# Moving the per-token sum of expert results from VectorE to accumulating gather DMAs, with new accumulators, semaphores and output stores

A Trainium2 kernel in raw Bass, reviewed for correctness before it was run.

## The reference

~~~python
import numpy as np
import jax
import jax.numpy as jnp
def _softmax(x, axis=-1):
    return jax.nn.softmax(x, axis=axis)
def _gelu(x):
    return jax.nn.gelu(x, approximate=True)
def _silu(x):
    return jax.nn.silu(x)
def _sigmoid(x):
    return jax.nn.sigmoid(x)
def _layernorm(x, axis=-1, eps=1e-05):
    m = jnp.mean(x, axis=axis, keepdims=True)
    v = jnp.var(x, axis=axis, keepdims=True)
    return (x - m) / jnp.sqrt(v + eps)
def _scatter_add(tgt, idx, src, axis=0):
    return tgt.at[idx].add(src)
def _segment_sum(src, seg, n):
    return jax.ops.segment_sum(src, seg, n)
kernel_name = 'mk_prb_d1_jaxref_r4_4ffff2'
def setup_inputs(seed: int=0):
    np.random.seed(seed)
    _w = jnp.asarray
    def _L0_attn_setup():
        import jax, jax.numpy as jnp
        import numpy as np
        B_SZ, T, D_MODEL, N_STATE = (4, 1024, 256, 64)
        D_FF = (int(8 / 3 * D_MODEL) + 7) // 8 * 8
        EPS = 1e-06
        def _rmsnorm(x, w):
            rms = jnp.sqrt(jnp.mean(x * x, axis=-1, keepdims=True) + EPS)
            return x / rms * w
        key = jax.random.key(seed)
        ks = jax.random.split(key, 8)
        return {'x': jax.random.normal(ks[0], (B_SZ, T, D_MODEL), dtype=jnp.float32), 'log_lambda': jax.random.normal(ks[1], (N_STATE,), dtype=jnp.float32) * 0.5 + 3.0, 'B_w': jax.random.normal(ks[2], (N_STATE, D_MODEL), dtype=jnp.float32) / np.sqrt(D_MODEL), 'C_w': jax.random.normal(ks[3], (D_MODEL, N_STATE), dtype=jnp.float32) / np.sqrt(N_STATE), 'D_skip': jnp.zeros((D_MODEL,), dtype=jnp.float32), 'ssm_norm_w': jnp.ones((D_MODEL,), dtype=jnp.float32), 'ffn_norm_w': jnp.ones((D_MODEL,), dtype=jnp.float32), 'w1': jax.random.normal(ks[4], (D_FF, D_MODEL), dtype=jnp.float32) / np.sqrt(D_MODEL), 'w2': jax.random.normal(ks[5], (D_MODEL, D_FF), dtype=jnp.float32) / np.sqrt(D_FF), 'w3': jax.random.normal(ks[6], (D_FF, D_MODEL), dtype=jnp.float32) / np.sqrt(D_MODEL)}
    _L0_attn_in = _L0_attn_setup()
    def _L0_ffn_setup():
        import jax, jax.numpy as jnp
        import numpy as np
        E = 32
        H = 256
        I = 128
        G = 8
        TKG = 4
        TOPK = 8
        NSH = 2
        SCALE = 2.5
        key = jax.random.key(seed)
        ks = jax.random.split(key, 10)
        s = 0.02
        return {'hidden_states': jax.random.normal(ks[0], (2, 256, H), jnp.float32), 'gate_w': jax.random.normal(ks[1], (E, H), jnp.float32) * s, 'gate_bias': jax.random.normal(ks[2], (E,), jnp.float32) * s, 'w_gate': jax.random.normal(ks[3], (E, I, H), jnp.float32) * s, 'w_up': jax.random.normal(ks[4], (E, I, H), jnp.float32) * s, 'w_down': jax.random.normal(ks[5], (E, H, I), jnp.float32) * s, 'sh_gate': jax.random.normal(ks[6], (I * NSH, H), jnp.float32) * s, 'sh_up': jax.random.normal(ks[7], (I * NSH, H), jnp.float32) * s, 'sh_down': jax.random.normal(ks[8], (H, I * NSH), jnp.float32) * s}
    _L0_ffn_in = _L0_ffn_setup()
    _d = {'L0_attn_x': _L0_attn_in['x'], 'L0_attn_log_lambda': _L0_attn_in['log_lambda'], 'L0_attn_B_w': _L0_attn_in['B_w'], 'L0_attn_C_w': _L0_attn_in['C_w'], 'L0_attn_D_skip': _L0_attn_in['D_skip'], 'L0_attn_ssm_norm_w': _L0_attn_in['ssm_norm_w'], 'L0_attn_ffn_norm_w': _L0_attn_in['ffn_norm_w'], 'L0_attn_w1': _L0_attn_in['w1'], 'L0_attn_w2': _L0_attn_in['w2'], 'L0_attn_w3': _L0_attn_in['w3'], 'L0_ffn_gate_w': _L0_ffn_in['gate_w'], 'L0_ffn_gate_bias': _L0_ffn_in['gate_bias'], 'L0_ffn_w_gate': _L0_ffn_in['w_gate'], 'L0_ffn_w_up': _L0_ffn_in['w_up'], 'L0_ffn_w_down': _L0_ffn_in['w_down'], 'L0_ffn_sh_gate': _L0_ffn_in['sh_gate'], 'L0_ffn_sh_up': _L0_ffn_in['sh_up'], 'L0_ffn_sh_down': _L0_ffn_in['sh_down']}
    _x0 = _d['L0_attn_x']
    _d['L0_attn_x'] = jax.random.normal(jax.random.fold_in(jax.random.key(seed), 1), (16, 512, 256), dtype=_x0.dtype)
    del _x0
    return _d
def reference(L0_attn_x, L0_attn_log_lambda, L0_attn_B_w, L0_attn_C_w, L0_attn_D_skip, L0_attn_ssm_norm_w, L0_attn_ffn_norm_w, L0_attn_w1, L0_attn_w2, L0_attn_w3, L0_ffn_gate_w, L0_ffn_gate_bias, L0_ffn_w_gate, L0_ffn_w_up, L0_ffn_w_down, L0_ffn_sh_gate, L0_ffn_sh_up, L0_ffn_sh_down):
    def _L0_attn_ref(x, log_lambda, B_w, C_w, D_skip, ssm_norm_w, ffn_norm_w, w1, w2, w3):
        import jax, jax.numpy as jnp
        import numpy as np
        B_SZ, T, D_MODEL, N_STATE = (4, 1024, 256, 64)
        D_FF = (int(8 / 3 * D_MODEL) + 7) // 8 * 8
        EPS = 1e-06
        def _rmsnorm(x, w):
            rms = jnp.sqrt(jnp.mean(x * x, axis=-1, keepdims=True) + EPS)
            return x / rms * w
        u = _rmsnorm(x, ssm_norm_w)
        lam = jax.nn.sigmoid(log_lambda)
        Bu = jnp.einsum('btd,nd->btn', u, B_w)
        def step(h, bu_t):
            h = lam * h + bu_t
            return (h, h)
        h0 = jnp.zeros((x.shape[0], log_lambda.shape[0]), dtype=x.dtype)
        _, hs = jax.lax.scan(step, h0, jnp.swapaxes(Bu, 0, 1))
        hs = jnp.swapaxes(hs, 0, 1)
        y = jnp.einsum('btn,dn->btd', hs, C_w) + D_skip * u
        x = x + y
        z = _rmsnorm(x, ffn_norm_w)
        gate = jax.nn.silu(jnp.einsum('btd,fd->btf', z, w1))
        val = jnp.einsum('btd,fd->btf', z, w3)
        ffn = jnp.einsum('btf,df->btd', gate * val, w2)
        return x + ffn
    def _L0_ffn_ref(hidden_states, gate_w, gate_bias, w_gate, w_up, w_down, sh_gate, sh_up, sh_down):
        import jax, jax.numpy as jnp
        import numpy as np
        E = 32
        H = 256
        I = 128
        G = 8
        TKG = 4
        TOPK = 8
        NSH = 2
        SCALE = 2.5
        B, S, Hd = hidden_states.shape
        h = hidden_states.reshape(-1, Hd)
        logits = h.astype(jnp.float32) @ gate_w.T
        scores = jax.nn.sigmoid(logits)
        sc = scores + gate_bias
        grp = sc.reshape(-1, G, E // G)
        group_scores = jax.lax.top_k(grp, 2)[0].sum(-1)
        gidx = jax.lax.top_k(group_scores, TKG)[1]
        gmask = jnp.sum(jax.nn.one_hot(gidx, G, dtype=sc.dtype), axis=1)
        smask = jnp.repeat(gmask, E // G, axis=1)
        masked = jnp.where(smask > 0, sc, jnp.zeros_like(sc))
        tki = jax.lax.top_k(masked, TOPK)[1]
        tkw = jnp.take_along_axis(scores, tki, axis=1)
        tkw = tkw / (tkw.sum(-1, keepdims=True) + 1e-20)
        tkw = tkw * SCALE
        combine = (jax.nn.one_hot(tki, E, dtype=tkw.dtype) * tkw[..., None]).sum(1)
        g = jax.nn.silu(jnp.einsum('th,eih->tei', h, w_gate))
        u = jnp.einsum('th,eih->tei', h, w_up)
        routed = jnp.einsum('tei,ehi->th', g * u * combine[:, :, None], w_down)
        sg = jax.nn.silu(h @ sh_gate.T)
        shared = sg * (h @ sh_up.T) @ sh_down.T
        return (routed + shared).reshape(B, S, Hd)
    x = L0_attn_x
    xn = _layernorm(x, axis=-1)
    x = x + _L0_attn_ref(xn, L0_attn_log_lambda, L0_attn_B_w, L0_attn_C_w, L0_attn_D_skip, L0_attn_ssm_norm_w, L0_attn_ffn_norm_w, L0_attn_w1, L0_attn_w2, L0_attn_w3) + _L0_ffn_ref(xn, L0_ffn_gate_w, L0_ffn_gate_bias, L0_ffn_w_gate, L0_ffn_w_up, L0_ffn_w_down, L0_ffn_sh_gate, L0_ffn_sh_up, L0_ffn_sh_down)
    return x
_drawn_inputs = setup_inputs
def setup_inputs(seed=0):
    import zlib
    import numpy as np
    out = dict(_drawn_inputs(seed))
    spreads = {'L0_attn_D_skip': (0.0, 0.8),
     'L0_attn_ssm_norm_w': (1.0, 0.2),
     'L0_attn_ffn_norm_w': (1.0, 0.6)}
    factors = {'L0_ffn_gate_w': 8.0,
     'L0_ffn_gate_bias': 8.0,
     'L0_ffn_w_gate': 8.0,
     'L0_ffn_w_up': 8.0,
     'L0_ffn_w_down': 8.0,
     'L0_ffn_sh_gate': 8.0,
     'L0_ffn_sh_up': 8.0,
     'L0_ffn_sh_down': 8.0}
    for name, (base, spread) in spreads.items():
        noise = np.random.default_rng([zlib.crc32(name.encode()), seed]).standard_normal(out[name].shape)
        drawn = base * np.exp(spread * noise) if base else spread * noise
        out[name] = jnp.asarray(drawn.astype(out[name].dtype))
    for name, factor in factors.items():
        out[name] = (out[name] * factor).astype(out[name].dtype)
    return out
~~~

## The kernel before

This version passed the check below.

Parts that the change does not touch are left out, as marked.

~~~python
from contextlib import ExitStack
import concourse.bass as bass
from concourse import mybir
P = 128
F32 = mybir.dt.float32
BF16 = mybir.dt.bfloat16
U32 = mybir.dt.uint32
ALU = mybir.AluOpType
ACT = mybir.ActivationFunctionType
AX_X = mybir.AxisListType.X
ds = bass.ds
D = 256
DC = D // P
N_STATE = 64
D_FF = 688
FT = -(-D_FF // P)
E = 32
NG = 8
EG = E // NG
TOP_GROUPS = 4
K = 8
INNER = 128
SHARED = 256
ROUTE_SCALE = 2.5
LN_EPS = 1e-5
RMS_EPS = 1e-6
WEXP = 3 * D
ROW = D + E
GT = 4
G = GT * P
class Steps:
    def __init__(self, eng, sem):
        self.eng, self.sem, self.n = eng, sem, 0
    def done(self, ins):
        ins.then_inc(self.sem, 1)
        self.n += 1
    def wait(self):
        self.eng.wait_ge(self.sem, self.n)
def build(nc, x, log_lambda, BT, CT, D_skip, ssm_w, ssm_w_col, ffn_w_col, w13T, w2T, gateT, gate_bias, wexp,
          shguT, shdT, out):
    T = x.shape[0]
    NT = T // P
    GROUPS = T // G
    HALVES = 2
    HT = NT // HALVES
    HW = HT * E
    NTILE = HT * K + E
    PAIRS = NTILE // 2
    ALL = HALVES * PAIRS
    NSLOT = NTILE * P
    SPAN = NSLOT + E * P
    TE_C = -(-NTILE // P)
    RING = 4
    CH = FT + SHARED // P
    HALF = CH // 2
    FIRST = 9
    LATE = range(FIRST, GROUPS)
    QUARTER = HT // 4
    assert GROUPS == 16 and NT == 64 and CH == 8 and NTILE % 2 == 0
    sorted_rows = [nc.dram_tensor(f"sorted_rows{h_}", [SPAN, ROW], F32).ap() for h_ in range(HALVES)]
    results = [nc.dram_tensor(f"results{h_}", [NSLOT, D], F32).ap() for h_ in range(HALVES)]
    parts = nc.dram_tensor("parts", [T, D], F32).ap()
    te_dram = nc.dram_tensor("te_dram", [HALVES, 2, P * TE_C], U32).ap()
    with ExitStack() as ctx:
        def sb(name, shape, dt=F32):
            return ctx.enter_context(nc.sbuf_tensor(name, shape, dt))
        def sem(name):
            return ctx.enter_context(nc.semaphore(name))
        def sems(name, n):
            return [sem(f"{name}{j}") for j in range(n)]
        big = sb("big", [P, E * WEXP])
        AT_X = 11264
        AT_ROWS = AT_X + 4 * GT * D
        assert AT_ROWS + HT * ROW == E * WEXP
        xr = [big[:, AT_X + j * GT * D:AT_X + (j + 1) * GT * D].rearrange("p (t d) -> p t d", d=D) for j in range(4)]
        xe = sb("xe", [P, HT * ROW])
        rows_of = [big[:, AT_ROWS:].rearrange("p (t w) -> p t w", w=ROW), xe[:, :].rearrange("p (t w) -> p t w", w=ROW)]
        gathered_at = [xe[:, j * K * D:(j + 1) * K * D].rearrange("p (k d) -> p k d", d=D) for j in range(RING)]
        part_tile = [xe[:, (RING * K + j) * D:(RING * K + j + 1) * D] for j in range(RING)]
        w13 = sb("w13", [P, 2, DC, D_FF])
        w2 = sb("w2", [P, FT, D])
        shgu = sb("shgu", [P, 2, DC, SHARED])
        shd = sb("shd", [P, SHARED // P, D])
        bT = sb("bT", [P, DC, N_STATE])
        cT = sb("cT", [N_STATE, D])
        gT = sb("gT", [P, DC, E])
        skip_w = sb("skip_w", [P, D])
        ssmw_col = sb("ssmw_col", [P, DC])
        ffnw_col = sb("ffnw_col", [P, DC])
        bias_row = sb("bias_row", [P, E])
        loglam = sb("loglam", [N_STATE, 1])
        lam = sb("lam", [N_STATE, 1])
        lam_b = sb("lam_b", [N_STATE, G])
        ident = sb("ident", [P, P])
# ... lines 95 to 98 left out
        rms_eps = sb("rms_eps", [P, 1])
        slots = sb("slots", [P, NT, K], U32)
        te_row = sb("te_row", [1, 2 * HALVES * NTILE], U32)
        te_u = sb("te_u", [P, 2, TE_C], U32)
        bn6 = sb("bn6", [P, 2, GT, 6])
        mv = sb("mv", [P, NT, 2])
        rstd = sb("rstd", [P, NT])
        nmr = sb("nmr", [P, NT])
        rinv = sb("rinv", [P, NT])
        ssz = sb("ssz", [P, GT])
        rz = sb("rz", [P, GT])
        at = [0]
        def scratch(n):
            at[0] += n
            assert at[0] <= AT_X
            return big[:, at[0] - n:at[0]]
        logits = scratch(NT * E)
        scores = scratch(NT * E)
        sc, work, sel, table, wt = (scratch(HW) for _ in range(5))
        masked, slot_t, repl = table, table, work
        sel_et = scratch(HW // 2).bitcast(BF16)
        restart_et = scratch(256).bitcast(BF16)
        max8 = scratch(2 * 8 * K).rearrange("p (b t k) -> p b t k", b=2, k=K)
        top_slots = scratch(HT * K)
        ne, ntf, endt, base, nt_f, ones_e, full_f, full, unused_f, unused_i = (scratch(E) for _ in range(10))
        nt_u, full_u, unused_u = nt_f.bitcast(U32), full_f.bitcast(U32), unused_i.bitcast(U32)
        in_part = nt_f
        den = scratch(HT)
        te_cmp = scratch(TE_C * E).rearrange("p (c e) -> p c e", e=E)
        te_f = scratch(TE_C)
        tile_f = scratch(TE_C)
        tile_u = scratch(TE_C).bitcast(U32)
        pad_row = scratch(ROW)
        pad_starts = [scratch(E).bitcast(U32) for _ in range(HALVES)]
        ssmw_row = wt[:, 0:D]
        hi01, lo01, hi23, lo23 = (work[:, k * HT * NG:(k + 1) * HT * NG] for k in range(4))
        gs, rank, beats = (sel[:, k * HT * NG:(k + 1) * HT * NG] for k in range(3))
        gs_tg, rank_tg, beats_tg = (a.rearrange("p (t g) -> p t g", g=NG) for a in (gs, rank, beats))
        def te(a):
            return a.rearrange("p (t e) -> p t e", e=E)
        def scores_of(h):
            return te(scores)[:, h * HT:(h + 1) * HT, :]
        ARENA = 9472
        arena = sb("arena", [P, ARENA])
        at[0] = 0
        def take(n):
            at[0] += n
            assert at[0] <= ARENA
            return arena[:, at[0] - n:at[0]]
        xT = take(DC * G).rearrange("p (c n) -> p c n", c=DC)
        bu = take(GT * N_STATE).rearrange("p (t n) -> p t n", n=N_STATE)
# ... lines 150 to 154 left out
        HR = 3
        h = [take(G) for _ in range(HR)]
        gate = [take(G) for _ in range(2)]
        part_early = [take(GT * D).rearrange("p (t d) -> p t d", d=D) for _ in range(2)]
        assert at[0] == ARENA
        at[0] = at_zT
        a0_xT = [take(DC * G).rearrange("p (c n) -> p c n", c=DC) for _ in range(2)]
# ... lines 162 to 165 left out
        eg = [take(2 * P).rearrange("p (s n) -> p s n", n=P) for _ in range(2)]
        assert at[0] <= at_zT
        at[0] = at_zT
        ey = [take(2 * D).rearrange("p (s d) -> p s d", d=D) for _ in range(RING)]
# ... lines 170 to 173 left out
        ps = ctx.enter_context(nc.psum_tensor("ps", [P, 8, 512], F32))
        x_loaded = sems("x_loaded", 4)
        router_loaded = sem("router_loaded")
        consts_loaded = sem("consts_loaded")
# ... lines 178 to 202 left out
        starts_ready = sem("starts_ready")
        padded = sems("padded", HALVES)
        padded_by_pool = sem("padded_by_pool")
        routing_done = sem("routing_done")
        te_ready = sem("te_ready")
        te_stored = sems("te_stored", HALVES)
        te_loaded = sem("te_loaded")
        xn_ready = sem("xn_ready")
# ... lines 211 to 217 left out
        x1_ready = sem("x1_ready")
        x_used = sem("x_used")
        rms_z_ready = sem("rms_z_ready")
        z_ready = sem("z_ready")
# ... lines 222 to 226 left out
        down_done = sem("down_done")
        part_ready = sem("part_ready")
        part_stored = sems("part_stored", 2)
        scattered = [sems(f"scattered{h_}_", 4) for h_ in range(HALVES)]
        wexp_loaded = sem("wexp_loaded")
        rows_loaded = sems("rows_loaded", RING)
        rposed = sem("rposed")
        rT_ready = sem("rT_ready")
        wgu_ready = sem("wgu_ready")
        egu_ready = sem("egu_ready")
        eg_ready = sem("eg_ready")
        eh_ready = sem("eh_ready")
        ey_ready = sem("ey_ready")
        ey_act = sem("ey_act")
        ey_dve = sem("ey_dve")
        ey_stored = sems("ey_stored", RING)
        gathered = sems("gathered", RING)
        part_loaded = sems("part_loaded", RING)
        summed = sem("summed")
        out_stored = sems("out_stored", RING)
        block = ctx.enter_context(nc.Block())
        CONSTS = 13
        WEXP_LOADS = 1 + 1 + 4
        def f_rows(s):
            return P if s < CH - 1 else D_FF - (FT - 1) * P
        def group_rows(t, g):
            return t[g * G:(g + 1) * G, :].rearrange("(t p) d -> p t d", p=P)
        def xn_of(g):
            if g in LATE:
                return xn_late
            return rows_of[g // 8][:, g % 8 * GT:(g % 8 + 1) * GT, 0:D]
        def x_of(g):
            return xr[g % 4]
        def part_of(g):
            return part_late[g % 3] if g in LATE else part_early[g % 2]
        def pair_rows(of_halves, n):
            at_row = n % PAIRS * 2 * P
            return of_halves[n // PAIRS][at_row:at_row + 2 * P, :].rearrange("(s p) w -> p s w", p=P)
        def combine_after(n):
            return [i for i in range(HT) if PAIRS + 6 + i * 13 // 3 == n]
        def results_stored(eng, pairs):
            for q in range(RING):
                eng.wait_ge(ey_stored[q], 16 * len(range(q, pairs, RING)))
        def scattered_all(eng, half):
            for j in range(4):
                eng.wait_ge(scattered[half][j], 16 * K * QUARTER)
        @block.sync
        def _(sp):
            def load_x(n, g):
                sp.dma_start(xr[n % 4], group_rows(x, g)).then_inc(x_loaded[n % 4], 16)
            def load_x_a0(n):
                if n >= 4:
                    sp.wait_ge(a0_xn_dve, n - 3)
                    sp.wait_ge(a0_xn_act, n - 3)
                load_x(n, n % GROUPS)
            for n in range(8):
                load_x_a0(n)
            for dst, src in ((bT[:, :, :], BT), (ssmw_col[:, :], ssm_w_col),
# ... lines 285 to 293 left out
                sp.dma_start(dst, src).then_inc(consts_loaded, 16)
            for n in range(8, GROUPS + 4):
                load_x_a0(n)
            sp.wait_ge(routing_consts_made, 1)
            for half in range(HALVES):
                sp.dma_start(sorted_rows[half][HT * K * P:NSLOT, :]
                             .rearrange("(t p) w -> p t w", p=P),
                             pad_row.unsqueeze(1).to_broadcast([P, E, ROW])).then_inc(padded[half], 16)
# ... lines 302 to 307 left out
            def turn_tile_experts(half):
# ... lines 309 to 312 left out
                for k in range(2):
                    at_row = (k * HALVES + half) * NTILE
                    sp.dma_start(te_row[:, at_row:at_row + NTILE], te_dram[half, k:k + 1, 0:NTILE]
                                 ).then_inc(te_loaded, 16)
            def load_wexp(lo, hi):
                sp.dma_start(big[:, lo:hi], wexp[:, lo:hi]).then_inc(wexp_loaded, 16)
            def store_part(g):
                sp.wait_ge(part_ready, g + 1)
                sp.dma_start(group_rows(parts, g), part_of(g)).then_inc(part_stored[g % 2], 16)
            store_padding(0, range(E // 2))
            for g in range(FIRST - 1):
                if g + 4 < FIRST:
                    sp.wait_ge(x_used, g + 1)
                    load_x(g + 4, g + 4)
                store_part(g)
                if g == 1:
# ... lines 329 to 333 left out
                if g == 5:
                    sp.wait_ge(routing_done, 2)
                    sp.wait_ge(padded[0], 16 * (E // 2 + 1))
                    sp.wait_ge(padded_by_pool, 16 * (E // 2))
                    sp.wait_ge(padded[1], 16 * (E + 1))
                    load_wexp(0, AT_X)
            sp.wait_ge(x_used, FIRST)
            load_wexp(AT_X, AT_ROWS)
            sp.wait_ge(xposed, FIRST)
            for j in range(4):
                sp.wait_ge(scattered[0][j], 16 * K * QUARTER)
                load_wexp(AT_ROWS + j * QUARTER * ROW, AT_ROWS + (j + 1) * QUARTER * ROW)
            store_part(FIRST - 1)
            def load_rows(n):
                sp.dma_start(rows[n % RING], pair_rows(sorted_rows, n)).then_inc(rows_loaded[n % RING], 16)
            def load_part(i):
                if i >= RING:
                    sp.wait_ge(summed, i - RING + 1)
                sp.dma_start(part_tile[i % RING], parts[i * P:(i + 1) * P, :]).then_inc(part_loaded[i % RING], 16)
            def store_out(i):
                sp.wait_ge(summed, i + 1)
                sp.dma_start(out[i * P:(i + 1) * P, :], gathered_at[i % RING][:, 0, :]).then_inc(out_stored[i % RING], 16)
            sp.wait_ge(zposed, FIRST)
            sp.wait_ge(gu_ready, CH * (FIRST - 1) + 2)
            sp.wait_ge(rms_z_ready, FIRST)
            for n in range(RING):
                load_rows(n)
            for par in range(2):
                sp.wait_ge(part_stored[par], 16 * len(range(par, FIRST, 2)))
            for n in range(ALL):
                sp.wait_ge(ey_act, n + 1)
                sp.wait_ge(ey_dve, n + 1)
                sp.dma_start(pair_rows(results, n), ey[n % RING]).then_inc(ey_stored[n % RING], 16)
                if n + RING == PAIRS:
                    scattered_all(sp, 1)
                if n + RING < ALL:
                    load_rows(n + RING)
                for i in combine_after(n + 6):
                    load_part(i)
                for i in combine_after(n - 2):
                    store_out(i)
            assert not combine_after(ALL - 2) and not combine_after(ALL - 1)
            sp.wait_ge(wgu_ready, ALL)
            for g in range(FIRST, FIRST + 4):
                load_x(g, g)
            for i in range(HT, HT + GT):
                load_part(i)
            for g in LATE:
                for t in range(GT):
                    store_out((g - 1) * GT + t)
                    if t == 2 and g + 4 < GROUPS:
                        sp.wait_ge(x_used, g + 1)
                        load_x(g + 4, g + 4)
            for t in range(GT):
                store_out((GROUPS - 1) * GT + t)
            for q in range(RING):
                sp.wait_ge(out_stored[q], 16 * (NT // RING))
        @block.gpsimd
        def _(pool):
            step = Steps(pool, pool_step)
            step.done(nc.gpsimd.memset(ident[:, :], 0.0))
            step.done(nc.gpsimd.memset(before[:, :], 1.0))
            nc.gpsimd.memset(ones_bf[:, :], 1.0)
            nc.gpsimd.memset(zeros_bf[:, :], 0.0)
            nc.gpsimd.memset(ln_eps[:, :], LN_EPS)
            nc.gpsimd.memset(rms_eps[:, :], RMS_EPS)
            step.wait()
            nc.gpsimd.affine_select(out=ident[:, :], in_=ident[:, :], compare_op=ALU.not_equal, fill=1.0, base=0,
                                    pattern=[[-1, P]], channel_multiplier=1)
            nc.gpsimd.affine_select(out=before[:, :], in_=before[:, :], compare_op=ALU.is_gt, fill=0.0, base=0,
                                    pattern=[[1, P]], channel_multiplier=-1).then_inc(consts_made, 1)
            nc.gpsimd.memset(pad_row, 0.0)
# ... lines 406 to 408 left out
            step.wait()
            nc.gpsimd.memset(restart_et.rearrange("p (e t) -> p e t", t=HT)[:, :, 0:1], 0.0
                             ).then_inc(routing_consts_made, 1)
            pool.wait_ge(starts_ready, 1)
            pool.wait_ge(padded[0], 16)
            for e in range(E // 2, E):
                start = pool.value_load(pad_starts[0][0:1, e:e + 1], min_val=0, max_val=SPAN - P)
                pool.dma_start(sorted_rows[0][ds(start, P), :], pad_row).then_inc(padded_by_pool, 16)
            pool.wait_ge(padded_by_pool, 16 * (E // 2))
            pool.wait_ge(padded[0], 16 * (E // 2 + 1))
            for half in range(HALVES):
                if half:
                    pool.wait_ge(padded[1], 16 * (E + 1))
                pool.wait_ge(routing_done, half + 1)
                for t in range(HT):
                    for k in range(K):
                        pool.indirect_dma_start(
                            out=sorted_rows[half],
                            out_offset=bass.IndirectOffsetOnAxis(ap=slots[:, half * HT + t, k:k + 1], axis=0),
                            in_=rows_of[half][:, t, :], in_offset=None).then_inc(scattered[half][t // QUARTER], 16)
            scattered_all(pool, 1)
            for half in range(HALVES):
                results_stored(pool, PAIRS * (half + 1))
                for i in range(half * HT, (half + 1) * HT):
                    if i >= RING:
                        pool.wait_ge(out_stored[i % RING], 16 * (i // RING))
                    for k in range(K):
                        pool.indirect_dma_start(
                            out=gathered_at[i % RING][:, k, :], out_offset=None, in_=results[half],
                            in_offset=bass.IndirectOffsetOnAxis(ap=slots[:, i, k:k + 1], axis=0)
                        ).then_inc(gathered[i % RING], 16)
        @block.scalar
        def _(act):
            step = Steps(act, act_step)
            act.dma_start(gT[:, :, :], gateT).then_inc(router_loaded, 16)
            act.wait_ge(consts_made, 1)
            def a0_std(g):
                act.wait_ge(var_ready, g + 1)
                nc.scalar.activation(rstd[:, g * GT:(g + 1) * GT], mv[:, g * GT:(g + 1) * GT, 1], ACT.Sqrt,
                                     bias=ln_eps[:, :]).then_inc(std_ready, 1)
            def a0_normalise(g):
                act.wait_ge(nmr_ready, g + 1)
                for t in range(GT // 2, GT):
                    i = g * GT + t
                    last = nc.scalar.activation(xn_a0(g)[:, t, :], xr[g % 4][:, t, :],
                                                ACT.Identity, bias=nmr[:, i:i + 1], scale=rstd[:, i:i + 1])
                last.then_inc(a0_xn_act, 1)
            def xn_a0(g):
                return rows_of[g // 8][:, g % 8 * GT:(g % 8 + 1) * GT, 0:D]
            def a0_copy(g):
                act.wait_ge(a0_xposed, g + 1)
# ... lines 460 to 465 left out
            def a0_keep_logits(g):
                act.wait_ge(a0_logits_ready, g + 1)
                nc.scalar.activation(logits[:, g * GT * E:(g + 1) * GT * E], ps[:, 6 + g % 2, 0:GT * E], ACT.Copy
                                     ).then_inc(logits_kept, 1)
            for g in range(-3, GROUPS):
                if 0 <= g + 2 < GROUPS:
                    a0_normalise(g + 2)
                if 0 <= g + 1 < GROUPS:
                    a0_copy(g + 1)
                if 0 <= g + 3 < GROUPS:
                    a0_std(g + 3)
                if g >= 0:
# ... lines 478 to 481 left out
            nc.scalar.activation(rinv[:, :], rinv[:, :], ACT.Sqrt, bias=rms_eps[:, :]).then_inc(rms_x_ready, 1)
            a0_keep_logits(GROUPS - 1)
            def xT_copy(n):
                act.wait_ge(xposed, n + 1)
# ... lines 486 to 509 left out
            def act_group(g, more):
                for s in range(CH):
                    gate_tile(g, s)
                    if more and s == 1:
                        xT_copy(g + 1)
                    if more and s == 5:
                        rms_z(g + 1)
                if more:
# ... lines 518 to 520 left out
            nc.scalar.activation(lam[:, :], loglam[:, :], ACT.Sigmoid).then_inc(lam_ready, 1)
            act.wait_ge(logits_kept, GROUPS)
            nc.scalar.activation(scores, logits, ACT.Sigmoid).then_inc(scores_ready, 1)
            rms_z(0)
# ... lines 525 to 538 left out
            def e_out(n):
# ... lines 540 to 543 left out
                nc.scalar.activation(ey[n % RING][:, 0, :], ps[:, 4 + 2 * (n % 2), 0:D], ACT.Copy,
                                     scale=rows[n % RING][:, 0, ds(e + D, 1)]).then_inc(ey_act, 1)
            act.wait_ge(te_loaded, 16 * 2 * HALVES)
            for par in range(2):
                act.wait_ge(part_stored[par], 16 * len(range(par, FIRST, 2)))
            rT_copy(0)
            for n in range(ALL):
# ... lines 551 to 557 left out
            e_out(ALL - 1)
            act.wait_ge(ey_dve, ALL)
            xT_copy(FIRST)
            results_stored(act, ALL)
# ... lines 562 to 566 left out
        def _(dve):
# ... lines 568 to 650 left out
            def r_bases(half):
# ... lines 652 to 666 left out
                do(tsc(base, base, float(P), 1.0, ALU.mult, ALU.add))
                tsc(pad_starts[half], full, float(P), None, ALU.mult).then_inc(starts_ready, 1)
            def r_slot_table(half):
                do(tt(te(slot_t).rearrange("p t e -> p e t"), work.rearrange("p (e t) -> p e t", t=HT),
# ... lines 671 to 685 left out
            def r_tile_experts(half):
                do(nc.vector.tensor_copy(tile_f, tile_u))
                do(tt(te_cmp, tile_f.unsqueeze(2).to_broadcast([P, TE_C, E]),
                      endt.unsqueeze(1).to_broadcast([P, TE_C, E]), ALU.is_ge))
                do(nc.vector.tensor_reduce(te_f, te_cmp, AX_X, ALU.add))
                do(tsc(te_f, te_f, float(E - 1), None, ALU.min))
                if half:
                    dve.wait_ge(te_stored[half - 1], 16)
                tsc(te_u[:, 0, :], te_f, float(WEXP), None, ALU.mult)
                do(nc.vector.tensor_copy(te_u[:, 1, :], te_f))
                dve.sem_inc(te_ready, 1)
            def r_choice(half, k):
                if k == 0:
                    r_pairs(half)
                    r_groups()
                elif k == 1:
                    for s in range(1, 5):
                        r_ranks(s)
                elif k == 2:
                    for s in range(5, 8):
                        r_ranks(s)
                    r_mask()
                elif k < 7:
                    r_top8(k - 3)
                else:
                    r_select()
            def route(g, s):
                if g == 0:
                    r_choice(0, s)
                for half, after in ((0, 1), (1, 4)):
                    if g == after and s == 0:
                        r_slot_table(half)
                        r_weights(half)
                    if g == after and s == 1:
                        r_tile_experts(half)
                k = (CH * g + s - 12) // 2
                if 0 <= k < 8 and s % 2 == 0:
                    r_choice(1, k)
            def route_late(g):
# ... lines 725 to 729 left out
            def a1_norm(g):
                if g in LATE:
                    dve.wait_ge(x_loaded[g % 4], 16 * ((GROUPS + g) // 4 + 1))
                    normalise(xn_late, x_of(g), g, GT).then_inc(xn_ready, 1)
            def bu_scale(n):
# ... lines 735 to 738 left out
            def scan(n):
                dve.wait_ge(buT_ready, n + 1)
                nc.vector.tensor_tensor_scan(hs, lam_b[:, :], ps[0:N_STATE, 1, :], 0.0, ALU.mult, ALU.add
                                             ).then_inc(hs_ready, 1)
            def make_x1(n):
# ... lines 744 to 747 left out
                do(last)
                do(tt(z, z, xn_of(n), ALU.add))
                dve.wait_ge(y_ready, n + 1)
                for b in range(2):
                    last = tt(x1[:, 2 * b:2 * b + 2, :], z[:, 2 * b:2 * b + 2, :],
                              ps[:, b, :].rearrange("p (t d) -> p t d", d=D), ALU.add)
                last.then_inc(x1_ready, 1)
                dve.wait_ge(x1_ready, n + 1)
                dve.wait_ge(x_loaded[n % 4], 16 * ((GROUPS + n) // 4 + 1))
                if 2 <= n < FIRST:
                    dve.wait_ge(part_stored[n % 2], 16 * (n // 2))
                tt(part_of(n), x_of(n), x1, ALU.add).then_inc(x_used, 1)
            def make_z(n):
                dve.wait_ge(rms_z_ready, n + 1)
                do(nc.vector.reciprocal(rz[:, :], ssz[:, :]))
                for t in range(GT):
                    last = tsc(z[:, t, :], x1[:, t, :], rz[:, t:t + 1], None, ALU.mult)
                last.then_inc(z_ready, 1)
            def h_tile(g, s):
                c = CH * g + s
                m = f_rows(s)
                dve.wait_ge(gate_ready, c + 1)
                if c >= HR:
                    dve.wait_ge(down_done, c - HR + 1)
                tt(h[c % HR][0:m, :], gate[s % 2][0:m, :], ps[0:m, 3 + 2 * (s % 2), :], ALU.mult).then_inc(h_made, 1)
            def finish_part(g):
                dve.wait_ge(down_done, CH * (g + 1))
                for b in range(2):
                    last = tt(part_of(g)[:, 2 * b:2 * b + 2, :], part_of(g)[:, 2 * b:2 * b + 2, :],
                              ps[:, 6 + b, :].rearrange("p (t d) -> p t d", d=D), ALU.add)
                step.done(last)
                step.wait()
                dve.sem_inc(part_ready, 1)
            def combine(i):
                y = gathered_at[i % RING]
                dve.wait_ge(gathered[i % RING], 16 * K * (i // RING + 1))
                do(tt(y[:, 0:4, :], y[:, 0:4, :], y[:, 4:8, :], ALU.add))
                do(tt(y[:, 0:2, :], y[:, 0:2, :], y[:, 2:4, :], ALU.add))
                do(tt(y[:, 0, :], y[:, 0, :], y[:, 1, :], ALU.add))
                if i // GT in LATE:
                    rest = part_of(i // GT)[:, i % GT, :]
                else:
                    dve.wait_ge(part_loaded[i % RING], 16 * (i // RING + 1))
                    rest = part_tile[i % RING]
                tt(y[:, 0, :], y[:, 0, :], rest, ALU.add).then_inc(summed, 1)
            def dve_group(g, more):
                if more:
                    a1_norm(g + 1)
                for s in range(CH):
                    h_tile(g, s)
                    if g < FIRST:
                        route(g, s)
                    elif s % 2 == 1:
                        combine((g - 1) * GT + s // 2)
                    if more and s == 2:
                        bu_scale(g + 1)
                    if more and s == 3:
                        scan(g + 1)
                    if more and s == 4:
                        make_x1(g + 1)
                    if more and s == 6:
                        make_z(g + 1)
                finish_part(g)
                if g < FIRST:
                    route_late(g)
            do(tt(rinv[:, :], mv[:, :, 1], rstd[:, :], ALU.mult))
            tt(rinv[:, :], rinv[:, :], rstd[:, :], ALU.mult).then_inc(ms_x_ready, 1)
            dve.wait_ge(consts_loaded, 16 * CONSTS)
            for c in range(DC):
                last = tsc(bT[:, c, :], bT[:, c, :], ssmw_col[:, c:c + 1], None, ALU.mult)
            last.then_inc(bT_folded, 1)
            do(nc.vector.memset(lam_b[:, :], 1.0))
            do(tt(skip_w[:, :], skip_w[:, :], ssmw_row, ALU.mult))
            dve.wait_ge(rms_x_ready, 1)
            do(nc.vector.reciprocal(rinv[:, :], rinv[:, :]))
            bu_scale(0)
            dve.wait_ge(lam_ready, 1)
            do(tsc(lam_b[:, :], lam_b[:, :], lam[:, :], None, ALU.mult))
            scan(0)
            for c in range(DC):
                for m in range(2):
                    last = tsc(w13[:, m, c, :], w13[:, m, c, :], ffnw_col[:, c:c + 1], None, ALU.mult)
            last.then_inc(w13_folded, 1)
            make_x1(0)
# ... lines 832 to 836 left out
            def load_tables(n):
                dve.load(offsets[n // 2 % 3], te_row[0:1, 2 * n:2 * n + 4])
                dve.load(experts[n // 2 % 3], te_row[0:1, HALVES * NTILE + 2 * n:HALVES * NTILE + 2 * n + 4])
            def copy_weights(n):
                if n >= 2:
# ... lines 842 to 852 left out
            def e_out(n):
                e = dve.snap(experts[n // 2 % 3][2 * (n % 2) + 1], min_val=0, max_val=E - 1)
                dve.wait_ge(ey_ready, n + 1)
                if n >= RING:
                    dve.wait_ge(ey_stored[n % RING], 16 * (n // RING))
                tsc(ey[n % RING][:, 1, :], ps[:, 5 + 2 * (n % 2), 0:D], rows[n % RING][:, 1, ds(e + D, 1)], None,
                    ALU.mult).then_inc(ey_dve, 1)
            dve.wait_ge(te_loaded, 16 * 2 * HALVES)
            dve.wait_ge(wexp_loaded, 16 * WEXP_LOADS)
            for par in range(2):
                dve.wait_ge(part_stored[par], 16 * len(range(par, FIRST, 2)))
            load_tables(0)
            copy_weights(0)
            for n in range(ALL):
                if n + 1 < ALL:
                    if n % 2 == 1:
                        load_tables(n + 1)
                    copy_weights(n + 1)
                e_hidden(n)
                if n >= 1:
                    e_out(n - 1)
                for i in combine_after(n):
                    combine(i)
            e_out(ALL - 1)
            dve.wait_ge(ey_act, ALL)
            a1_norm(FIRST)
            bu_scale(FIRST)
            scan(FIRST)
            make_x1(FIRST)
            make_z(FIRST)
            results_stored(dve, ALL)
            for g in LATE:
                dve_group(g, g + 1 < GROUPS)
            for t in range(GT):
                combine((GROUPS - 1) * GT + t)
        @block.tensor
        def _(pe):
            mm, tp = nc.tensor.matmul, nc.tensor.transpose
            def a0_transpose(g):
                pe.wait_ge(a0_xn_dve, g + 1)
                pe.wait_ge(a0_xn_act, g + 1)
                src = rows_of[g // 8][:, g % 8 * GT:(g % 8 + 1) * GT, 0:D]
                for c in range(DC):
                    for t in range(GT):
                        last = tp(ps[:, 2 * (g % 2) + c, t * P:(t + 1) * P], src[:, t, c * P:(c + 1) * P], ident[:, :])
                last.then_inc(a0_xposed, 1)
            def a0_router(g):
                pe.wait_ge(a0_xT_ready, g + 1)
                for c in range(DC):
                    last = mm(ps[0:E, 4 + g % 2, :], gT[:, c, :], a0_xT[g % 2][:, c, :], start=c == 0, stop=c == DC - 1)
# ... lines 903 to 912 left out
            a0_transpose(0)
            for g in range(GROUPS):
                if g + 1 < GROUPS:
                    a0_transpose(g + 1)
                a0_router(g)
                if g >= 1:
                    a0_logits(g - 1)
            a0_logits(GROUPS - 1)
            def rank_product(half, b):
                cols = sel_et[:, 512 * b:512 * (b + 1)]
# ... lines 923 to 929 left out
            def transpose_x(n):
                if n in LATE:
                    pe.wait_ge(xn_ready, n - FIRST + 1)
                transpose_group(xn_of(n), xposed)
# ... lines 934 to 954 left out
            def gu_product(g, s):
# ... lines 956 to 958 left out
                m = f_rows(s)
                src = xT if s < 2 else zT
                w = shgu if s < 2 else w13
                lo = P * (s if s < 2 else s - 2)
                for u in range(2):
                    for c in range(DC):
# ... lines 965 to 967 left out
            def down_product(g, s):
                c = CH * g + s
                pe.wait_ge(h_made, c + 1)
                if s == 0:
                    if g > 0:
                        pe.wait_ge(part_ready, g)
                    for b in range(2):
                        mm(ps[:, 6 + b, :], zeros_bf[:, :],
# ... lines 976 to 982 left out
            def pe_group(g, more):
# ... lines 984 to 1003 left out
                if g in (0, 3):
# ... lines 1005 to 1007 left out
                    rank_product(g // 3, 1)
            pe.wait_ge(a0_xT_ready, GROUPS)
            transpose_x(0)
            pe.wait_ge(bT_folded, 1)
# ... lines 1012 to 1016 left out
            transpose_z(0)
            pe.wait_ge(logits_kept, GROUPS)
            for g in range(FIRST):
                pe_group(g, g + 1 < FIRST)
# ... lines 1021 to 1042 left out
            def e_down(n):
# ... lines 1044 to 1051 left out
                last.then_inc(ey_ready, 1)
            pe.wait_ge(te_loaded, 16 * 2 * HALVES)
            pe.wait_ge(zT_ready, FIRST)
            pe.wait_ge(part_ready, FIRST)
            r_transpose(0)
            pe.wait_ge(wexp_loaded, 16 * WEXP_LOADS)
# ... lines 1058 to 1070 left out
            transpose_z(FIRST)
            pe.wait_ge(ey_act, ALL)
            pe.wait_ge(ey_dve, ALL)
            for g in LATE:
                pe_group(g, g + 1 < GROUPS)
def kernel(**inputs):
# ... lines 1077 to 1104 left out
    args = [nc.dram_tensor(k, v.shape, mybir.dt.from_np(v.dtype), kind="ExternalInput").ap()
            for k, v in arrays.items()]
    out = nc.dram_tensor("out", arrays["in_x"].shape, F32, kind="ExternalOutput").ap()
# ... lines 1108 to 1111 left out
~~~

## The change

The eight expert results of each token used to be gathered into separate slots of `xe` and summed by VectorE. The change makes the gathers themselves accumulate: four group-sized accumulators `acc` are seeded with the stored part (or with a plain first gather for late groups), and each later gather adds in flight. For groups 0 to 7 the GpSimd queue loads, gathers and stores without VectorE. For late groups VectorE adds only the part and the FFN product, and SP stores the finished group.

~~~diff
--- before.py
+++ after.py
@@ -74,10 +74,9 @@
         assert AT_ROWS + HT * ROW == E * WEXP
         xr = [big[:, AT_X + j * GT * D:AT_X + (j + 1) * GT * D].rearrange("p (t d) -> p t d", d=D) for j in range(4)]
         xe = sb("xe", [P, HT * ROW])
         rows_of = [big[:, AT_ROWS:].rearrange("p (t w) -> p t w", w=ROW), xe[:, :].rearrange("p (t w) -> p t w", w=ROW)]
-        gathered_at = [xe[:, j * K * D:(j + 1) * K * D].rearrange("p (k d) -> p k d", d=D) for j in range(RING)]
-        part_tile = [xe[:, (RING * K + j) * D:(RING * K + j + 1) * D] for j in range(RING)]
+        acc = [xe[:, j * GT * D:(j + 1) * GT * D].rearrange("p (t d) -> p t d", d=D) for j in range(RING)]
         w13 = sb("w13", [P, 2, DC, D_FF])
         w2 = sb("w2", [P, FT, D])
         shgu = sb("shgu", [P, 2, DC, SHARED])
         shd = sb("shd", [P, SHARED // P, D])
@@ -239,12 +238,12 @@
         ey_ready = sem("ey_ready")
         ey_act = sem("ey_act")
         ey_dve = sem("ey_dve")
         ey_stored = sems("ey_stored", RING)
-        gathered = sems("gathered", RING)
+        gathered = [sems(f"gathered{j}_", GT) for j in range(RING)]
         part_loaded = sems("part_loaded", RING)
-        summed = sem("summed")
-        out_stored = sems("out_stored", RING)
+        sums_stored = sems("sums_stored", RING)
+        out_stored = sem("out_stored")
         block = ctx.enter_context(nc.Block())
         CONSTS = 13
         WEXP_LOADS = 1 + 1 + 4
         def f_rows(s):
@@ -261,10 +260,11 @@
             return part_late[g % 3] if g in LATE else part_early[g % 2]
         def pair_rows(of_halves, n):
             at_row = n % PAIRS * 2 * P
             return of_halves[n // PAIRS][at_row:at_row + 2 * P, :].rearrange("(s p) w -> p s w", p=P)
-        def combine_after(n):
-            return [i for i in range(HT) if PAIRS + 6 + i * 13 // 3 == n]
+        def sums_gathered(eng, g, k):
+            for t in range(GT):
+                eng.wait_ge(gathered[g % RING][t], 16 * (K * (g // RING) + k))
         def results_stored(eng, pairs):
             for q in range(RING):
                 eng.wait_ge(ey_stored[q], 16 * len(range(q, pairs, RING)))
         def scattered_all(eng, half):
@@ -345,15 +345,14 @@
                 load_wexp(AT_ROWS + j * QUARTER * ROW, AT_ROWS + (j + 1) * QUARTER * ROW)
             store_part(FIRST - 1)
             def load_rows(n):
                 sp.dma_start(rows[n % RING], pair_rows(sorted_rows, n)).then_inc(rows_loaded[n % RING], 16)
-            def load_part(i):
-                if i >= RING:
-                    sp.wait_ge(summed, i - RING + 1)
-                sp.dma_start(part_tile[i % RING], parts[i * P:(i + 1) * P, :]).then_inc(part_loaded[i % RING], 16)
-            def store_out(i):
-                sp.wait_ge(summed, i + 1)
-                sp.dma_start(out[i * P:(i + 1) * P, :], gathered_at[i % RING][:, 0, :]).then_inc(out_stored[i % RING], 16)
+            def store_out(g):
+                if g < FIRST:
+                    sums_gathered(sp, g, K)
+                else:
+                    sp.wait_ge(part_ready, g + 1)
+                sp.dma_start(group_rows(out, g), acc[g % RING]).then_inc(out_stored, 16)
             sp.wait_ge(zposed, FIRST)
             sp.wait_ge(gu_ready, CH * (FIRST - 1) + 2)
             sp.wait_ge(rms_z_ready, FIRST)
             for n in range(RING):
@@ -367,28 +366,20 @@
                 if n + RING == PAIRS:
                     scattered_all(sp, 1)
                 if n + RING < ALL:
                     load_rows(n + RING)
-                for i in combine_after(n + 6):
-                    load_part(i)
-                for i in combine_after(n - 2):
-                    store_out(i)
-            assert not combine_after(ALL - 2) and not combine_after(ALL - 1)
             sp.wait_ge(wgu_ready, ALL)
             for g in range(FIRST, FIRST + 4):
                 load_x(g, g)
-            for i in range(HT, HT + GT):
-                load_part(i)
             for g in LATE:
-                for t in range(GT):
-                    store_out((g - 1) * GT + t)
-                    if t == 2 and g + 4 < GROUPS:
-                        sp.wait_ge(x_used, g + 1)
-                        load_x(g + 4, g + 4)
-            for t in range(GT):
-                store_out((GROUPS - 1) * GT + t)
-            for q in range(RING):
-                sp.wait_ge(out_stored[q], 16 * (NT // RING))
+                if g + 4 < GROUPS:
+                    sp.wait_ge(x_used, g + 1)
+                    load_x(g + 4, g + 4)
+                store_out(g - 1)
+            store_out(GROUPS - 1)
+            for j in range(RING):
+                sp.wait_ge(sums_stored[j], 16 * len(range(j, FIRST - 1, RING)))
+            sp.wait_ge(out_stored, 16 * (GROUPS - FIRST + 1))
         @block.gpsimd
         def _(pool):
             step = Steps(pool, pool_step)
             step.done(nc.gpsimd.memset(ident[:, :], 0.0))
@@ -426,18 +417,49 @@
                             out=sorted_rows[half],
                             out_offset=bass.IndirectOffsetOnAxis(ap=slots[:, half * HT + t, k:k + 1], axis=0),
                             in_=rows_of[half][:, t, :], in_offset=None).then_inc(scattered[half][t // QUARTER], 16)
             scattered_all(pool, 1)
-            for half in range(HALVES):
-                results_stored(pool, PAIRS * (half + 1))
-                for i in range(half * HT, (half + 1) * HT):
-                    if i >= RING:
-                        pool.wait_ge(out_stored[i % RING], 16 * (i // RING))
-                    for k in range(K):
+            def sums_free(g):
+                if g - RING < FIRST - 1:
+                    pool.wait_ge(sums_stored[g % RING], 16 * (g // RING))
+                else:
+                    pool.wait_ge(out_stored, 16 * (g - RING - FIRST + 2))
+            def load_part(g):
+                if g >= RING:
+                    sums_free(g)
+                pool.dma_start(acc[g % RING], group_rows(parts, g)).then_inc(part_loaded[g % RING], 16)
+            def gather_sums(g):
+                if g < FIRST:
+                    pool.wait_ge(part_loaded[g % RING], 16 * (g // RING + 1))
+                else:
+                    sums_free(g)
+                for k in range(K):
+                    for t in range(GT):
+                        if k:
+                            pool.wait_ge(gathered[g % RING][t], 16 * (K * (g // RING) + k))
                         pool.indirect_dma_start(
-                            out=gathered_at[i % RING][:, k, :], out_offset=None, in_=results[half],
-                            in_offset=bass.IndirectOffsetOnAxis(ap=slots[:, i, k:k + 1], axis=0)
-                        ).then_inc(gathered[i % RING], 16)
+                            out=acc[g % RING][:, t, :], out_offset=None, in_=results[g // (GROUPS // HALVES)],
+                            in_offset=bass.IndirectOffsetOnAxis(ap=slots[:, g * GT + t, k:k + 1], axis=0),
+                            compute_op=ALU.add if k or g < FIRST else ALU.bypass
+                        ).then_inc(gathered[g % RING][t], 16)
+            def store_sums(g):
+                sums_gathered(pool, g, K)
+                pool.dma_start(group_rows(out, g), acc[g % RING]).then_inc(sums_stored[g % RING], 16)
+            for par in range(2):
+                pool.wait_ge(part_stored[par], 16 * len(range(par, FIRST, 2)))
+            for g in range(RING):
+                load_part(g)
+            results_stored(pool, PAIRS)
+            for g in range(FIRST - 1):
+                gather_sums(g)
+                if g >= 1:
+                    store_sums(g - 1)
+                if g >= 2 and g + 2 < FIRST:
+                    load_part(g + 2)
+            store_sums(FIRST - 2)
+            results_stored(pool, ALL)
+            for g in range(FIRST - 1, GROUPS):
+                gather_sums(g)
         @block.scalar
         def _(act):
             step = Steps(act, act_step)
             act.dma_start(gT[:, :, :], gateT).then_inc(router_loaded, 16)
@@ -770,44 +792,36 @@
                 if c >= HR:
                     dve.wait_ge(down_done, c - HR + 1)
                 tt(h[c % HR][0:m, :], gate[s % 2][0:m, :], ps[0:m, 3 + 2 * (s % 2), :], ALU.mult).then_inc(h_made, 1)
             def finish_part(g):
+                whole = acc[g % RING] if g in LATE else part_of(g)
                 dve.wait_ge(down_done, CH * (g + 1))
                 for b in range(2):
-                    last = tt(part_of(g)[:, 2 * b:2 * b + 2, :], part_of(g)[:, 2 * b:2 * b + 2, :],
+                    last = tt(whole[:, 2 * b:2 * b + 2, :], whole[:, 2 * b:2 * b + 2, :],
                               ps[:, 6 + b, :].rearrange("p (t d) -> p t d", d=D), ALU.add)
                 step.done(last)
                 step.wait()
                 dve.sem_inc(part_ready, 1)
-            def combine(i):
-                y = gathered_at[i % RING]
-                dve.wait_ge(gathered[i % RING], 16 * K * (i // RING + 1))
-                do(tt(y[:, 0:4, :], y[:, 0:4, :], y[:, 4:8, :], ALU.add))
-                do(tt(y[:, 0:2, :], y[:, 0:2, :], y[:, 2:4, :], ALU.add))
-                do(tt(y[:, 0, :], y[:, 0, :], y[:, 1, :], ALU.add))
-                if i // GT in LATE:
-                    rest = part_of(i // GT)[:, i % GT, :]
-                else:
-                    dve.wait_ge(part_loaded[i % RING], 16 * (i // RING + 1))
-                    rest = part_tile[i % RING]
-                tt(y[:, 0, :], y[:, 0, :], rest, ALU.add).then_inc(summed, 1)
+            def add_sums(g):
+                sums_gathered(dve, g, K)
+                do(tt(acc[g % RING], acc[g % RING], part_of(g), ALU.add))
             def dve_group(g, more):
                 if more:
                     a1_norm(g + 1)
                 for s in range(CH):
                     h_tile(g, s)
                     if g < FIRST:
                         route(g, s)
-                    elif s % 2 == 1:
-                        combine((g - 1) * GT + s // 2)
                     if more and s == 2:
                         bu_scale(g + 1)
                     if more and s == 3:
                         scan(g + 1)
                     if more and s == 4:
                         make_x1(g + 1)
                     if more and s == 6:
                         make_z(g + 1)
+                if g in LATE:
+                    add_sums(g)
                 finish_part(g)
                 if g < FIRST:
                     route_late(g)
             do(tt(rinv[:, :], mv[:, :, 1], rstd[:, :], ALU.mult))
@@ -870,22 +884,17 @@
                     copy_weights(n + 1)
                 e_hidden(n)
                 if n >= 1:
                     e_out(n - 1)
-                for i in combine_after(n):
-                    combine(i)
             e_out(ALL - 1)
             dve.wait_ge(ey_act, ALL)
             a1_norm(FIRST)
             bu_scale(FIRST)
             scan(FIRST)
             make_x1(FIRST)
             make_z(FIRST)
-            results_stored(dve, ALL)
             for g in LATE:
                 dve_group(g, g + 1 < GROUPS)
-            for t in range(GT):
-                combine((GROUPS - 1) * GT + t)
         @block.tensor
         def _(pe):
             mm, tp = nc.tensor.matmul, nc.tensor.transpose
             def a0_transpose(g):
~~~

## The check

The check is the build for the chip, then a run in the instruction-level simulator with its race detector on. The run must end, and the outputs must be finite and agree with the reference within bounds. The ways it can end:

A. it passes
B. a data race: two accesses to the same memory (SBUF, PSUM or DRAM) that nothing orders, a PSUM bank conflict among them
C. a semaphore race: a wait that different increments can meet, or an increment or clear that is not ordered with a wait and can change what the wait sees
D. deadlock or hang: instructions wait on each other for ever, whether the build finds the cycle, the simulator stops, or the run times out
E. NaN or inf turns up in an output or on the way
F. wrong values: finite, but they differ from the reference by more than the check allows
G. a read of memory that was never written or still holds another tile's data, or an access out of bounds
H. the build refuses the kernel: no space, an operand or instruction that the hardware rules do not allow, or a check of the builder such as low-precision accumulation
I. the chip stops the program with an error

## The review, before the run

**Numbers.** GROUPS=16, GT=4, RING=4, K=8, FIRST=9, PAIRS=144, ALL=288. `acc[j]` covers `xe` columns 1024j to 1024j+1023.

**First writes to `xe`.** The old contents are `rows_of[1]`, read by the half-1 scatters and by `xn_of(8)`. Pool passes `scattered_all(pool, 1)` and then both full `part_stored` totals (80 and 64). The second implies `finish_part(8)`, and so the transposes and `make_x1(8)`. Safe.

**Gather chain.** Each `gathered[j][t]` has one DMA in flight. The wait `16 * (K * (g // RING) + k)` precedes every gather with k≥1, and k=0 follows `part_loaded` or `sums_free`. No two accumulates overlap on the same bytes. Safe.

**Seeding.** Groups 0 to 8 add onto the loaded part. Groups 9 to 15 use bypass for k=0, so no stale data is summed. `load_part` runs for 0 to 3, then for 4 to 8 inside the loop. `load_part(8)` needs `sums_stored[0] >= 32`, and `store_sums(4)` was issued one trip earlier. Group 8 is gathered from `results[1]` after `results_stored(pool, ALL)`. Safe.

**Removed `results_stored(dve, ALL)`.** `h` may share arena space with `ey`, whose stores may still be in flight. `h_tile` waits for `gate_ready`, and ScalarE produces the late gates only after its own `results_stored(act, ALL)`. The order survives.

**VectorE tail.** `add_sums` waits for all 8 gathers. `finish_part` then adds PSUM into `acc`, waits on its step and raises `part_ready`. PE's `pe.wait_ge(part_ready, g)` still protects banks 6 and 7. `part_late` is read earlier than before, so its three slots suffice.

**Deadlock.** Gather 12 needs `store_out(8)`, which needs gather 8 and `x_used >= 10`, raised before the late loop. Gathers 13 to 15 need stores 9 to 11. No cycle found.

**Final counts.** `sums_stored` reaches 32 on each of four semaphores. `out_stored` receives 8 DMAs, and the last wait is 128. These agree.

**Least trusted: the single `out_stored`.** `out_stored = sem("out_stored")` replaces four semaphores. SP raises it by 16 for each of `store_out(8)` to `store_out(15)`. Pool reuses an accumulator on partial counts: `pool.wait_ge(out_stored, 16 * (g - RING - FIRST + 2))` gives 16 for g=12, 32 for g=13, 48 for g=14 and 64 for g=15.

The wait for 16 is meant to say that store 8 has finished reading `acc[0]`. That holds only if store 9 cannot raise the semaphore first. Store 9 waits for `part_ready >= 10`, which comes from `finish_part(9)`, `add_sums(9)` and gather 9. Gather 9 waits for `sums_stored[1] >= 32`, not for any output store. Gathers 10 and 11 are free of `out_stored` in the same way. SP never waits for store 8 before it issues stores 9, 10 and 11.

Up to four stores can therefore be in flight on one semaphore while Pool waits for 16. Any mixture of their increments meets that wait, and gather 12 may then overwrite `acc[0]` while store 8 still reads it. Issue order on SP does not repair this. The Trainium skill's "DMA: Bandwidth & Descriptors" page says completion is not FIFO per issuing engine, and asks for one semaphore per in-flight slot.

The other DMA semaphores visible here are split per slot (`x_loaded`, `rows_loaded`, `ey_stored`, `sums_stored`), waited on at a full total, or have an ordered producer chain. The old `out_stored[i % RING]` followed that rule too. Likely simulated timing would finish store 8 well before store 9, so values should be right. A detector that follows ordering should still object.

**Remaining doubts.** The builder may restrict an accumulating gather into SBUF, although the issuing engine is the right one. The detector may treat one queue's completions as ordered, or report the `acc[0]` overlap as a data race instead. Numerics are fp32 sums in another order.

A 22%, B 8%, C 60%, D 2%, E 1%, F 2%, G 1%, H 3%, I 1%
Forecast: C

## The result

The version failed with a semaphore race.

~~~text
SemaphoreRace: Pool (I-5402) waits for semaphore $211 out_stored >= 16, which can be met by SP (I-2022) (incremented it to 16) and also by SP (I-2030) (incremented it to 48): on hardware the wait may pass after either.
~~~

## The repair

A later version passed the same check. Against the failing version:

~~~diff
--- before.py
+++ after.py
@@ -236,19 +236,19 @@
         eg_ready = sem("eg_ready")
         eh_ready = sem("eh_ready")
         ey_ready = sem("ey_ready")
         ey_act = sem("ey_act")
         ey_dve = sem("ey_dve")
         ey_stored = sems("ey_stored", RING)
         gathered = [sems(f"gathered{j}_", GT) for j in range(RING)]
         part_loaded = sems("part_loaded", RING)
         sums_stored = sems("sums_stored", RING)
-        out_stored = sem("out_stored")
+        out_stored = sems("out_stored", RING)
         block = ctx.enter_context(nc.Block())
         CONSTS = 13
         WEXP_LOADS = 1 + 1 + 4
         def f_rows(s):
             return P if s < CH - 1 else D_FF - (FT - 1) * P
         def group_rows(t, g):
             return t[g * G:(g + 1) * G, :].rearrange("(t p) d -> p t d", p=P)
         def xn_of(g):
             if g in LATE:
@@ -345,19 +345,19 @@
                 load_wexp(AT_ROWS + j * QUARTER * ROW, AT_ROWS + (j + 1) * QUARTER * ROW)
             store_part(FIRST - 1)
             def load_rows(n):
                 sp.dma_start(rows[n % RING], pair_rows(sorted_rows, n)).then_inc(rows_loaded[n % RING], 16)
             def store_out(g):
                 if g < FIRST:
                     sums_gathered(sp, g, K)
                 else:
                     sp.wait_ge(part_ready, g + 1)
-                sp.dma_start(group_rows(out, g), acc[g % RING]).then_inc(out_stored, 16)
+                sp.dma_start(group_rows(out, g), acc[g % RING]).then_inc(out_stored[g % RING], 16)
             sp.wait_ge(zposed, FIRST)
             sp.wait_ge(gu_ready, CH * (FIRST - 1) + 2)
             sp.wait_ge(rms_z_ready, FIRST)
             for n in range(RING):
                 load_rows(n)
             for par in range(2):
                 sp.wait_ge(part_stored[par], 16 * len(range(par, FIRST, 2)))
             for n in range(ALL):
                 sp.wait_ge(ey_act, n + 1)
@@ -372,19 +372,19 @@
                 load_x(g, g)
             for g in LATE:
                 if g + 4 < GROUPS:
                     sp.wait_ge(x_used, g + 1)
                     load_x(g + 4, g + 4)
                 store_out(g - 1)
             store_out(GROUPS - 1)
             for j in range(RING):
                 sp.wait_ge(sums_stored[j], 16 * len(range(j, FIRST - 1, RING)))
-            sp.wait_ge(out_stored, 16 * (GROUPS - FIRST + 1))
+                sp.wait_ge(out_stored[j], 16 * len([g for g in range(FIRST - 1, GROUPS) if g % RING == j]))
         @block.gpsimd
         def _(pool):
             step = Steps(pool, pool_step)
             step.done(nc.gpsimd.memset(ident[:, :], 0.0))
             step.done(nc.gpsimd.memset(before[:, :], 1.0))
             nc.gpsimd.memset(ones_bf[:, :], 1.0)
             nc.gpsimd.memset(zeros_bf[:, :], 0.0)
             nc.gpsimd.memset(ln_eps[:, :], LN_EPS)
             nc.gpsimd.memset(rms_eps[:, :], RMS_EPS)
@@ -416,19 +416,19 @@
                         pool.indirect_dma_start(
                             out=sorted_rows[half],
                             out_offset=bass.IndirectOffsetOnAxis(ap=slots[:, half * HT + t, k:k + 1], axis=0),
                             in_=rows_of[half][:, t, :], in_offset=None).then_inc(scattered[half][t // QUARTER], 16)
             scattered_all(pool, 1)
             def sums_free(g):
                 if g - RING < FIRST - 1:
                     pool.wait_ge(sums_stored[g % RING], 16 * (g // RING))
                 else:
-                    pool.wait_ge(out_stored, 16 * (g - RING - FIRST + 2))
+                    pool.wait_ge(out_stored[g % RING], 16 * ((g - FIRST + 1) // RING))
             def load_part(g):
                 if g >= RING:
                     sums_free(g)
                 pool.dma_start(acc[g % RING], group_rows(parts, g)).then_inc(part_loaded[g % RING], 16)
             def gather_sums(g):
                 if g < FIRST:
                     pool.wait_ge(part_loaded[g % RING], 16 * (g // RING + 1))
                 else:
                     sums_free(g)
~~~

## Why

**The fault.** The change puts every store issued by SP's `store_out` on one semaphore: `out_stored = sem("out_stored")`, raised by `.then_inc(out_stored, 16)`. The final wait for 128 covers all eight stores, 8 to 15, and is unambiguous. The partial waits on it in `sums_free` are not.

**The waiter.** Pool calls `sums_free(g)` from `gather_sums` for each late group. For g = 9, 10 and 11, `g - RING` is 5, 6 and 7, which is below `FIRST - 1` = 8, so those wait on `sums_stored`. For g = 12 the other branch is taken, and `16 * (g - RING - FIRST + 2)` is 16 × 1 = 16. For g = 13, 14 and 15 it is 32, 48 and 64. Only g = 12 waits for 16, so I-5402 in the message is that wait. It must mean that store 8 has finished reading `acc[0]`, because gather 12 writes `acc[0]` next.

**What can meet it.** Store 8 takes the count to 16, store 9 to 32, store 10 to 48 and store 11 to 64, if they complete in order. Store 9 waits for `part_ready` ≥ 10, which follows `add_sums(9)` and gather 9. Gather 9 waits for `sums_stored[1]`. Stores 10 and 11 depend in the same way on gathers 10 and 11.

Pool has issued all three gathers before it reaches the wait of g = 12, and SP never waits for store 8 before issuing the next store. Stores 8 to 11 can therefore all be in flight. Nothing makes the first 16 increments come from store 8.

**The message.** The increment to 16 is the first store, `store_out(8)`. The increment to 48 is the third, `store_out(10)`. The tool says that the wait may pass after either. Why it names the third store and not the second is not settled by the text; by the code, store 9 is no better ordered.

**The repair.** Three edits remove the fault together:

- `out_stored = sems("out_stored", RING)` gives each accumulator slot its own semaphore.
- `.then_inc(out_stored[g % RING], 16)` raises the one for the slot just stored.
- `pool.wait_ge(out_stored[g % RING], 16 * ((g - FIRST + 1) // RING))` waits on that slot. For g = 12, 13, 14 and 15 the factor is 4//4, 5//4, 6//4 and 7//4, each 1, so each wait is for 16 on its own semaphore.

Slot 0 now receives only stores 8 and 12. Store 12 needs `part_ready` ≥ 13, hence gather 12, hence the wait itself. Only store 8 can meet the wait, and the same argument holds for slots 1 to 3. This cures the fault: the wait again names the store whose buffer is about to be overwritten.

The changed final wait follows from the split: each semaphore must reach 32, for two stores per slot. It is needed for completeness but does not address the reported race. The repair contains no unrelated lines.

**Not settled.** The message reports one wait. By the code, the waits for 32, 48 and 64 share its weakness: stores up to 12, 13 and 14 respectively can have been issued by the time Pool waits there. No run shows these separately. Making SP wait for each store before issuing the next would also order the increments; that is not run.

## On a chip

Yes, it could do harm: the Trainium skill's "DMA: Bandwidth & Descriptors" page says that completion is not FIFO per issuing engine, and that a wait on a semaphore shared by DMAs in flight can pass before the earlier one has fully landed. Gather 12 could then overwrite `acc[0]` while store 8 still reads it, and rows of group 8 in `out` would be wrong. How often real timing would let store 9 or 10 catch up with store 8 is not shown.

## The review in hindsight

The review forecast C and named the exact wait, 16 for g = 12, before the run. The deciding step was to ask what else could raise `out_stored` by then: "Gather 9 waits for `sums_stored[1] >= 32`, not for any output store." Following gathers 10 and 11 in the same way showed that "Up to four stores can therefore be in flight on one semaphore while Pool waits for 16."

It also separated the sound final wait for 128 from the partial waits, which kept it from condemning the semaphore for the wrong reason. It pointed to the old `out_stored[i % RING]` as the form that the change gave up, and the repair returns to that form.

It did not predict which second store the tool would name, and the printed code and message do not explain that choice. The remaining clearances, such as the accumulating gathers and the final counts of `sums_stored`, are consistent with the later version passing, since the repair leaves those lines alone.

## What to carry to other kernels

When a change merges per-slot DMA semaphores into one, list every wait on it and ask which DMAs can have been issued by then. A wait for the total of all of them is not ambiguous in this way. A wait for part of that total shows that a particular DMA has finished only if the others that can have been issued by then cannot reach the count without it. Issue order on one queue does not give that, so keep one semaphore per slot in flight, and check that the slot's next DMA is held behind the wait.
